# A change to a kernel

A Trainium2 kernel in raw Bass. Each change is traced through the code before it is run; then its result is given, and at the end why.

## The inputs

From the reference program:

~~~python
kernel_name = 'mk_adj_resnorm_d1_adj_r2_c05e53'
_drawn_inputs = setup_inputs
def setup_inputs(seed: int=0):
    np.random.seed(seed)
    _w = jnp.asarray
    def _rec_inputs():
        import jax
        import jax.numpy as jnp
        _gk = jax.random.key(seed)
        x = -0.0004039 + 1 * jax.random.normal(jax.random.fold_in(_gk, 1), (32, 256, 384), jnp.float32)
        _a = jax.random.bernoulli(jax.random.fold_in(_gk, 2), 0.03125, (32, 256, 256))
        _af = _a.astype(jnp.float32)
        adj = _af
        return (x, adj)
    x, adj = _rec_inputs()
    def _L0_gnn_setup():
        import jax, jax.numpy as jnp
        import numpy as np
        B, L, H = (8, 1024, 384)
        LN_EPS = 1e-12
        key = jax.random.key(seed)
        ks = jax.random.split(key, 10)
        hidden_state = jax.random.normal(ks[0], (B, L, H), dtype=jnp.float32)
        adjacency = jax.random.randint(ks[1], (B, L, L), 0, 2).astype(jnp.float32)
        bound = 1.0 / np.sqrt(H)
        W_left = jax.random.normal(ks[2], (H, H), dtype=jnp.float32) * np.sqrt(2.0 / (H + H))
        b_left = jax.random.uniform(ks[3], (H,), minval=-bound, maxval=bound, dtype=jnp.float32)
        W_self = jax.random.normal(ks[4], (H, H), dtype=jnp.float32) * np.sqrt(2.0 / (H + H))
        b_self = jax.random.uniform(ks[5], (H,), minval=-bound, maxval=bound, dtype=jnp.float32)
        W_right = jax.random.normal(ks[6], (H, H), dtype=jnp.float32) * np.sqrt(2.0 / (H + H))
        b_right = jax.random.uniform(ks[7], (H,), minval=-bound, maxval=bound, dtype=jnp.float32)
        gamma = jnp.ones((H,), dtype=jnp.float32)
        beta = jnp.zeros((H,), dtype=jnp.float32)
        return {'hidden_state': hidden_state, 'adjacency': adjacency, 'W_left': W_left, 'b_left': b_left, 'W_self': W_self, 'b_self': b_self, 'W_right': W_right, 'b_right': b_right, 'gamma': gamma, 'beta': beta}
    _L0_gnn_all = _L0_gnn_setup()
    _L0_gnn_in = {k: v for k, v in _L0_gnn_all.items() if k in ('W_left', 'b_left', 'W_self', 'b_self', 'W_right', 'b_right', 'gamma', 'beta')}
    del _L0_gnn_all
    return {'x': x, 'adj': adj, 'L0_gnn_W_left': _L0_gnn_in['W_left'], 'L0_gnn_b_left': _L0_gnn_in['b_left'], 'L0_gnn_W_self': _L0_gnn_in['W_self'], 'L0_gnn_b_self': _L0_gnn_in['b_self'], 'L0_gnn_W_right': _L0_gnn_in['W_right'], 'L0_gnn_b_right': _L0_gnn_in['b_right'], 'L0_gnn_gamma': _L0_gnn_in['gamma'], 'L0_gnn_beta': _L0_gnn_in['beta']}
def setup_inputs(seed=0):
    import zlib
    import numpy as np
    out = dict(_drawn_inputs(seed))
    spreads = {'L0_gnn_gamma': (1.0, 0.2), 'L0_gnn_beta': (0.0, 0.1)}
    factors = {'L0_gnn_b_self': 8.0}
    for name, (base, spread) in spreads.items():
        noise = np.random.default_rng([zlib.crc32(name.encode()), seed]).standard_normal(out[name].shape)
        drawn = base * np.exp(spread * noise) if base else spread * noise
        out[name] = jnp.asarray(drawn.astype(out[name].dtype))
    for name, factor in factors.items():
        out[name] = (out[name] * factor).astype(out[name].dtype)
    return out
~~~

## The kernel

This version passes the check below. Parts that the changes do not touch are left out, as marked.

~~~python
from contextlib import ExitStack
import concourse.bass as bass
from concourse import mybir
P = 128
UNROLL = 4
F32 = mybir.dt.float32
F32R = mybir.dt.float32r
ALU = mybir.AluOpType
ACT = mybir.ActivationFunctionType
AX = mybir.AxisListType.X
LN1_EPS = 1e-12
LN2_EPS = 1e-5
SUM_EPS = 1e-10
class Batch:
    def __init__(self, turn, u):
        self.turn, self.u = turn, u
        self.b = UNROLL * turn + u if isinstance(turn, int) else None
    def plus(self, d):
        return Batch(self.turn, self.u + d)
    def exists(self, batches):
        return self.b is None or 0 <= self.b < batches
    def n(self, per, c=0):
        return self.turn * (UNROLL * per) + (self.u * per + c)
    def slot(self, ring):
        return self.u % ring
    def loads(self, ring, c=0):
        return self.turn * (16 * UNROLL // ring) + 16 * (self.u // ring + c)
def every_batch(eng, batches, one):
    turns = batches // UNROLL
    for u in range(UNROLL):
        one(Batch(0, u))
    with eng.Fori(1, turns - 1) as turn:
        for u in range(UNROLL):
            one(Batch(turn, u))
    for u in range(UNROLL):
        one(Batch(turns - 1, u))
def gnn_resnorm(nc, x, x_t, adj, wt_left, b_left, wt_self, b_self, wt_right, b_right, gamma, beta, out):
    BATCHES, L, H = x.shape
    T = L // P
    C = H // P
# ... lines 41 to 49 stand in the diff
    ONE = H
    HE = H + 2
    R = 32
# ... lines 53 to 60 stand in the diff
            return ctx.enter_context(nc.sbuf_tensor(name, shape, dt))
        def psum(name, shape):
            return ctx.enter_context(nc.psum_tensor(name, shape, F32))
        def sem(name):
            return ctx.enter_context(nc.semaphore(name))
        ident = sb("ident", [P, P])
        zeros = sb("zeros", [P, HE], F32R)
        minus_half = sb("minus_half", [P, 2 * T])
        w_raw = [sb(f"w_raw{w}", [P, C, H]) for w in range(3)]
        w_hi = [sb(f"w_hi{w}", [P, C, H], F32R) for w in range(3)]
        w_lo = [sb(f"w_lo{w}", [P, C, H], F32R) for w in range(3)]
        bias = [sb(f"bias{w}", [P, HE]) for w in range(3)]
        gamma_sb = sb("gamma_sb", [P, H])
        beta_sb = sb("beta_sb", [P, H])
        x_sb = [sb(f"x_sb{i}", [P, T, H]) for i in range(UNROLL)]
        xt_sb = [sb(f"xt_sb{i}", [P, C, L]) for i in range(UNROLL)]
        adj_sb = [sb(f"adj_sb{i}", [P, T, L]) for i in range(UNROLL)]
        xt_hi = [sb(f"xt_hi{i}", [P, C, L], F32R) for i in range(UNROLL)]
        xt_lo = [sb(f"xt_lo{i}", [P, C, L], F32R) for i in range(UNROLL)]
# ... lines 80 to 85 left out
        delta = sb("delta", [P, T, L])
        on_diag = sb("on_diag", [P, T, P])
        turned = sb("turned", [P, Q * T * T * R])
        dt_raw = sb("dt_raw", [P, Q, T * T, R])
        cross_turned = sb("cross_turned", [P, Q * T * T * R])
        cross_raw = sb("cross_raw", [P, Q, T, T * R])
        dt_full = sb("dt_full", [P, 2, T * T, P], F32R)
# ... lines 93 to 104 left out
        normed = sb("normed", [P, T, H])
        scaled = sb("scaled", [P, T, H])
        shifted = sb("shifted", [P, T, H])
        ps_scores = [psum(f"ps_scores{i}", [P, T, L]) for i in range(2)]
        ps_proj = [psum(f"ps_proj{i}", [P, BANK]) for i in range(PBANKS)]
        ps_ctx = psum("ps_ctx", [P, T, BANK])
# ... lines 111 to 118 stand in the diff
        ident_ready = sem("ident_ready")
        minus_half_ready = sem("minus_half_ready")
        zeros_ready = sem("zeros_ready")
        ones_ready = sem("ones_ready")
        moments_ready = sem("moments_ready")
        w_hi_ready = sem("w_hi_ready")
        w_lo_ready = [sem(f"w_lo_ready{w}") for w in range(3)]
        banks_opened = sem("banks_opened")
        scores_ready = sem("scores_ready")
# ... lines 128 to 133 stand in the diff
        cross_loaded = sem("cross_loaded")
        proj_ready = sem("proj_ready")
        ctx_ready = sem("ctx_ready")
        xt_hi_ready = sem("xt_hi_ready")
        neg_max_ready = sem("neg_max_ready")
        exp_ready = sem("exp_ready")
        dt_hi_ready = sem("dt_hi_ready")
# ... lines 141 to 145 left out
        xt_lo_ready = sem("xt_lo_ready")
        delta_ready = sem("delta_ready")
        diag_ready = sem("diag_ready")
        dt_lo_ready = sem("dt_lo_ready")
# ... lines 150 to 157 left out
        stats2_ready = sem("stats2_ready")
# ... lines 159 to 172 left out
        x_rows = x.rearrange("b (t p) h -> b p t h", p=P)
        xt_rows = x_t.rearrange("b (c p) l -> b p c l", p=P)
        adj_rows = adj.rearrange("b (t p) m -> b p t m", p=P)
        out_rows = out.rearrange("b (t p) h -> b p t h", p=P)
        def bank(at, g):
            assert UNROLL * NG % PBANKS == 0
            return (at.u * NG + g) % PBANKS
        dt_dram = nc.dram_tensor("dt_dram", [P, Q * T * T * R], F32, kind="Internal")
        cross_dram = nc.dram_tensor("cross_dram", [P, Q * T * T * R], F32, kind="Internal")
        dt_rows, cross_rows = (d.rearrange("(a c) (q e) -> q c a e", c=R, q=Q) for d in (dt_dram, cross_dram))
        def last(at):
            return at.b == BATCHES - 1
        def order(at):
            return LAST_ORDER if last(at) else list(range(NG))
        block = ctx.enter_context(nc.Block())
        @block.sync
        def _(sp):
            def load(b, slot):
                sp.dma_start(x_sb[slot][:], x_rows[b]).then_inc(x_loaded[slot], 16)
                sp.dma_start(adj_sb[slot][:], adj_rows[b]).then_inc(adj_loaded[slot], 16)
# ... lines 193 to 202 stand in the diff
                sp.wait_ge(cross_turned_ready, at.n(1, 0))
                sp.dma_start(cross_dram[:], cross_turned[:]).then_inc(cross_stored, 16)
            def load_cross(at):
                sp.wait_ge(cross_stored, at.n(16, 0))
# ... lines 207 to 230 stand in the diff
                sp.dma_start(out_rows[at.n(1)], out_sb[at.slot(2)][:]).then_inc(stored[at.slot(2)], 16)
            def one(at):
                nxt, ahead, third = at.plus(1), at.plus(2), at.plus(3)
                if at.plus(-3).exists(BATCHES):
# ... lines 235 to 253 stand in the diff
            for b in (-3, -2):
                store(end.plus(b))
            final = end.plus(-1)
            for t in range(T):
                sp.wait_ge(out_ready, final.n(T, t + 1))
                if t == T - 1:
                    sp.wait_ge(last_half_ready, 1)
                sp.dma_start(out_rows[BATCHES - 1][:, t, :], out_sb[final.slot(2)][:, t, :]).then_inc(stored[final.slot(2)], 16)
            for i in range(2):
# ... lines 263 to 287 stand in the diff
                    for c in range(C):
                        mm = nc.tensor.matmul(ps_scores[at.slot(2)][:, t, :], xt(at, c, t * P, (t + 1) * P)[0], keys(xt(at, c, 0, L)[1]),
                                              start=(t == 0 and c == 0), stop=(c == C - 1), skip_group_check=True)
                mm.then_inc(cross_ready, 1)
            def squares(at):
                pe.wait_ge(cross_turned_ready, at.n(1, 0))
                for t in range(T):
                    for c in range(C):
                        mm = nc.tensor.matmul(ps_scores[at.slot(2)][:, t, :], xt(at, c, t * P, (t + 1) * P)[0], keys(xt(at, c, 0, L)[0]),
                                              start=False, stop=(c == C - 1), skip_group_check=True)
# ... lines 298 to 309 stand in the diff
                pe.wait_ge(ctx_seeded, at.n(T, t + 1))
                from_ = (dt_full, dt_left, dt_right)
                for which, blk, g in ATTEND[t]:
                    pe.wait_ge(proj_lo_ready, at.n(NSPLIT, g + 1))
                    hi, lo = (from_[which][:, half, blk, :] for half in range(2))
                    m_hi, m_lo = proj_hi[:, g, :], proj_lo[:, g, :]
                    for s, m in ((hi, m_hi), (hi, m_lo), (lo, m_hi)):
                        mm = nc.tensor.matmul(ps_ctx[:, t, 0:HE], s, m, start=False, stop=True, skip_group_check=True)
                mm.then_inc(ctx_ready, 1)
            pe.wait_ge(zeros_ready, 1)
            for to in (*(p[:, 0:HE] for p in ps_proj), *(ps_ctx[:, t, 0:HE] for t in range(T))):
                mm = nc.tensor.matmul(to, zeros[:, 0:P], zeros[:], start=True, stop=True)
            mm.then_inc(banks_opened, 1)
            pe.wait_ge(ident_ready, 1)
# ... lines 324 to 330 stand in the diff
                    squares(nxt)
                for i, g in enumerate(order(at)):
# ... lines 333 to 344 stand in the diff
            every_batch(pe, BATCHES, one)
        @block.scalar
        def _(act):
# ... lines 348 to 353 stand in the diff
                    nc.scalar.activation(ps_scores[at.slot(2)][:, t, :], ps_scores[at.slot(2)][:, t, :], ACT.Exp,
                                         bias=neg_max[:, t:t + 1], scale=-1.0,
# ... lines 356 to 366 stand in the diff
            def split_proj(at, g):
# ... lines 368 to 382 stand in the diff
                act.wait_ge(shift_ready, at.n(1, 1))
                for t in range(T):
                    nc.scalar.activation(normed[:, t, :], ps_ctx[:, t, 0:H], ACT.Identity, bias=shift[at.slot(2)][:, t:t + 1],
                                         scale=rstd[at.slot(2)][:, t:t + 1]).then_inc(normed_ready, 1)
            def outputs(at):
                nxt = at.plus(1).slot(2)
                act.wait_ge(shift_ready, at.n(1, 2))
                if at.plus(-2).exists(BATCHES):
                    act.wait_ge(stored[at.slot(2)], at.loads(2, 0))
                for t in range(T):
                    nc.scalar.activation(out_sb[at.slot(2)][:, t, :], y_sb[at.slot(2)][:, t, :], ACT.Identity,
# ... lines 394 to 426 stand in the diff
                seed_proj(at, 5)
                if last(at):
# ... lines 429 to 441 stand in the diff
                seed_ctx(at, 1)
                if nxt.exists(BATCHES):
                    seed_proj(nxt, 2)
                if second.exists(BATCHES) and not last(at):
                    outputs(second)
                if nxt.exists(BATCHES):
                    seed_proj(nxt, 3)
            every_batch(act, BATCHES, one)
            end = Batch(BATCHES // UNROLL, 0)
            outputs(end.plus(-2))
            final = end.plus(-1)
            y, to = y_sb[final.slot(2)], out_sb[final.slot(2)]
            rs, sh = rstd[end.slot(2)], shift[end.slot(2)]
            act.wait_ge(stored[final.slot(2)], final.loads(2, 0))
            for t, h in ((0, 0), (1, H // 2)):
                act.wait_ge(last_shift_ready, t + 1)
                nc.scalar.activation(to[:, t, h:H], y[:, t, h:H], ACT.Identity, bias=sh[:, T + t:T + t + 1],
                                     scale=rs[:, T + t:T + t + 1]).then_inc(out_ready, 1)
# ... lines 460 to 466 stand in the diff
                dve.wait_ge(cross_ready, at.n(1, 0))
                if at.b != 1:
                    dve.wait_ge(cross_stored, at.n(16, -16))
                nc.vector.transpose(cross_turned[:].rearrange("p (k t r) -> p t k r", t=T, r=R),
                                    ps_scores[at.slot(2)][:].rearrange("p t (k c) -> p t k c", c=R)
                                    ).then_inc(cross_turned_ready, 1)
            def finish_scores(at):
                if at.b != 0:
                    dve.wait_ge(cross_loaded, at.n(64, 0))
                dve.wait_ge(scores_ready, at.n(1, 1))
                nc.vector.memset(gate[:], 0.0)
                for t in range(T):
                    ps = ps_scores[at.slot(2)][:, t, :].rearrange("p (q e) -> p q e", q=Q)
                    other = cross_raw[:, :, t, :]
                    if at.b == 0:
                        other = zeros[:, 0:L].bitcast(F32).rearrange("p (q e) -> p q e", q=Q)
                    nc.vector.tensor_tensor_reduce(ps, ps, other, -SCALE, LARGEST, ALU.add, ALU.min, neg_max[:, t:t + 1]
                                                   ).then_inc(neg_max_ready, 1)
            def deltas(at):
                dve.wait_ge(adj_loaded[at.slot(UNROLL)], at.loads(UNROLL, 1))
                dve.wait_ge(exp_ready, at.n(T, T))
                for t in range(T):
                    d, a = (tile[:, t, :].rearrange("p (h q c) -> p h q c", q=Q, c=R) for tile in (delta, adj_sb[at.slot(UNROLL)]))
                    nc.vector.tensor_tensor(d, ps_scores[at.slot(2)][:, t, :].rearrange("p (q h c) -> p h q c", q=Q, c=R), a, ALU.mult
# ... lines 491 to 498 stand in the diff
                dve.wait_ge(delta_ready, at.n(T, T))
                for t in range(T):
                    nc.vector.scalar_tensor_tensor(on_diag[:, t, :], delta[:, t, t * P:(t + 1) * P], 1.0, ident[:],
                                                   ALU.mult, ALU.mult, accum_out=diag[at.slot(2)][:, t:t + 1]
                                                   ).then_inc(diag_ready, 1)
            def split_proj(at, g):
                dve.wait_ge(proj_hi_ready, at.n(NSPLIT, g + 1))
                nc.vector.tensor_tensor(proj_lo[:, g, 0:H], ps_proj[bank(at, g)][:, 0:H],
# ... lines 507 to 512 stand in the diff
            def context_stats(at, t):
                dve.wait_ge(ctx_ready, at.n(T, t + 1))
                nc.vector.bn_stats(stats1[:, t, :], ps_ctx[:, t, 0:H]).then_inc(stats1_ready, 1)
            def norm_variances(at):
                dve.wait_ge(stats1_ready, at.n(T, T))
                nc.vector.scalar_tensor_tensor(denom[:], z_sum[at.slot(2)][:], SUM_EPS, ps_ctx[:, :, ONE], ALU.mult, ALU.add
                                               ).then_inc(denom_ready, 1)
                for t in range(T):
                    nc.vector.bn_aggr(moments[:, t, :], stats1[:, t, :]).then_inc(moments1_ready, 1)
                dve.wait_ge(denom_ready, at.n(1, 1))
                nc.vector.scalar_tensor_tensor(eps[:, 0:T], denom[:], LN1_EPS, denom[:], ALU.mult, ALU.mult
                                               ).then_inc(eps_ready, 1)
            def norm_var_eps(at, moments1, moments2):
                dve.wait_ge(moments1_ready, moments1)
                if moments2 is not None:
                    dve.wait_ge(moments2_ready, moments2)
                dve.wait_ge(eps_ready, moments1_eps(at))
                nc.vector.tensor_tensor(var_eps[:], moments[:, :, 1], eps[:], ALU.add).then_inc(var_eps_ready, 1)
            def moments1_eps(at):
                return at.n(1, 1)
            def norm_shift(at):
                dve.wait_ge(rstd_ready, at.n(1, 1))
                nc.vector.scalar_tensor_tensor(shift[at.slot(2)][:], moments[:, :, 0], -1.0, rstd[at.slot(2)][:], ALU.mult, ALU.mult
                                               ).then_inc(shift_ready, 1)
            def residual(at, t):
                dve.wait_ge(shifted_ready[t], at.n(1, 1))
                if t == 0:
                    dve.wait_ge(x_loaded[at.slot(UNROLL)], at.loads(UNROLL, 1))
                nc.vector.scalar_tensor_tensor(y_sb[at.slot(2)][:, t, :], shifted[:, t, :], 0.0, x_sb[at.slot(UNROLL)][:, t, :],
                                               ALU.max, ALU.add).then_inc(y_ready, 1)
            def residual_stats(at, t):
                dve.wait_ge(y_ready, at.n(T, t + 1))
                nc.vector.bn_stats(stats2[:, t, :], y_sb[at.slot(2)][:, t, :]).then_inc(stats2_ready, 1)
# ... lines 546 to 554 stand in the diff
            nc.vector.memset(bias[SELF][:, ONE + 1:HE], 0.0).then_inc(ones_ready, 1)
            nc.vector.memset(proj_hi[:, :, ONE:ONE + 1].bitcast(F32), 1.0)
            nc.vector.memset(proj_hi[:, :, ONE + 1:HE].bitcast(F32), 0.0)
            nc.vector.memset(proj_lo[:, :, ONE:HE].bitcast(F32), 0.0)
# ... lines 559 to 618 stand in the diff
            own, nxt = final.slot(2), end.slot(2)
            def last_variance(t):
                dve.wait_ge(stats1_ready, final.n(T, t + 1))
                nc.vector.scalar_tensor_tensor(denom[:, t:t + 1], z_sum[own][:, t:t + 1], SUM_EPS, ps_ctx[:, t, ONE:ONE + 1],
# ... lines 623 to 629 left out
            def last_centre(t):
                nc.vector.scalar_tensor_tensor(scaled[:, t, :], ps_ctx[:, t, 0:H], moments[:, t, 0:1], gamma_sb[:],
                                               ALU.subtract, ALU.mult).then_inc(last_scaled_ready, 1)
            def last_residual(t):
# ... lines 634 to 640 left out
                dve.wait_ge(stats2_ready, final.n(T, t + 1))
# ... lines 642 to 651 left out
            dve.wait_ge(moments2_ready, second.n(T, T))
# ... lines 653 to 657 left out
            dve.wait_ge(x_loaded[final.slot(UNROLL)], final.loads(UNROLL, 1))
# ... lines 659 to 672 left out
            nc.vector.tensor_scalar(out_sb[own][:, 1, 0:H // 2], y_sb[own][:, 1, 0:H // 2], rstd[nxt][:, T + 1:T + 2],
                                    shift[nxt][:, T + 1:T + 2], ALU.mult, ALU.add).then_inc(last_half_ready, 1)
        @block.gpsimd
        def _(pool):
            nc.gpsimd.memset(ident[:], 0.0).then_inc(ident_zeroed, 1)
            nc.gpsimd.memset(minus_half[:], -0.5).then_inc(minus_half_ready, 1)
            pool.wait_ge(ident_zeroed, 1)
# ... lines 680 to 688 stand in the diff
                    for to, sign in ((dt_left, 1), (dt_right, -1)):
                        nc.gpsimd.affine_select(out=to[:, :, t, :], in_=dt_full[:, :, (T + 1) * t, :].bitcast(F32), compare_op=ALU.is_gt,
                                                fill=0.0, base=0, pattern=[[0, 2], [-sign, P]], channel_multiplier=sign
# ... lines 692 to 701 left out
            def one(at):
                before = at.plus(-1)
                if before.exists(BATCHES):
                    power(before)
                pool.wait_ge(dt_lo_ready, at.n(1, 1))
# ... lines 707 to 716 left out
            for i, (to, k) in enumerate(((rstd[0], T), (rstd[1], 1), (rstd[0], T + 1))):
                pool.wait_ge(last_var_ready, i + 1)
                nc.gpsimd.tensor_tensor(to[:, k:k + 1], var_eps[:, k:k + 1], minus_half[:, k:k + 1], ALU.pow).then_inc(last_rstd_ready, 1)
# ... lines 720 to 738 left out
~~~

## The check

Each version is built for the chip and then run in the instruction-level simulator with its race detector on. The run must end, and the outputs must be finite and agree with the reference within bounds. A version can fail by a data race, a semaphore race, a deadlock, NaN or inf, wrong values, a read of memory that it has not written, or a refusal by the build. The simulator fills memory that was never written with NaN and refuses most reads of bytes that still belong to an earlier tile.

## Change 1, to the kernel above

~~~diff
--- before.py
+++ after.py
@@ -41,9 +41,9 @@
     assert T == 2 and C == 3 and BATCHES % UNROLL == 0
     SCALE = 1.0 / float(H) ** 0.5
     LEFT, RIGHT, SELF = range(3)
-    WARM_UP = 16
+    WARM_UP = 4
     LARGEST = 3.0e38
-    GROUPS = [(LEFT, 0), (RIGHT, 0), (LEFT, 1), (RIGHT, 1), (SELF, 0), (SELF, 1)]
+    GROUPS = [(LEFT, 0), (LEFT, 1), (RIGHT, 0), (RIGHT, 1), (SELF, 0), (SELF, 1)]
     NG, NSPLIT, PBANKS = 6, 4, 4
     LAST_ORDER = [0, 1, 2, 4, 3, 5]
     BANK = 512
@@ -53,8 +53,8 @@
     Q = P // R
     FULL, MASK_LEFT, MASK_RIGHT = range(3)
     ATTEND = [
-        [(MASK_LEFT, 0, 0), (MASK_RIGHT, 0, 1), (FULL, 1, 2)],
-        [(FULL, 2, 1), (MASK_LEFT, 1, 2), (MASK_RIGHT, 1, 3)],
+        [(MASK_LEFT, 0, 0), (MASK_RIGHT, 0, 2), (FULL, 1, 1)],
+        [(FULL, 2, 2), (MASK_LEFT, 1, 1), (MASK_RIGHT, 1, 3)],
     ]
     with ExitStack() as ctx:
         def sb(name, shape, dt=F32):
@@ -111,8 +111,9 @@
         x_loaded = [sem(f"x_loaded{i}") for i in range(UNROLL)]
         xt_loaded = [sem(f"xt_loaded{i}") for i in range(UNROLL)]
         adj_loaded = [sem(f"adj_loaded{i}") for i in range(UNROLL)]
-        w_loaded = [sem(f"w_loaded{w}") for w in range(3)]
-        biases_loaded = sem("biases_loaded")
+        first_xt_loaded = [sem(f"first_xt_loaded{c}") for c in range(C - 1)] + [xt_loaded[0]]
+        w_loaded = [[sem(f"w_loaded{w}_{c}") for c in range(C)] for w in range(3)]
+        bias_loaded = [sem(f"bias_loaded{w}") for w in range(3)]
         vectors_loaded = sem("vectors_loaded")
         stored = [sem(f"stored{i}") for i in range(2)]
         ident_zeroed = sem("ident_zeroed")
@@ -128,6 +129,8 @@
         turned_ready = sem("turned_ready")
         turned_stored = sem("turned_stored")
         dt_loaded = sem("dt_loaded")
+        first_dt_ready = sem("first_dt_ready")
+        ctx_opened = sem("ctx_opened")
         cross_ready = sem("cross_ready")
         cross_turned_ready = sem("cross_turned_ready")
         cross_stored = sem("cross_stored")
@@ -193,10 +196,10 @@
             def load_xt(b, slot):
                 sp.dma_start(xt_sb[slot][:], xt_rows[b]).then_inc(xt_loaded[slot], 16)
             def store_turned(at):
-                sp.wait_ge(turned_ready, at.n(1, 1))
+                sp.wait_ge(turned_ready, at.n(1, 0))
                 sp.dma_start(dt_dram[:], turned[:]).then_inc(turned_stored, 16)
             def load_turned(at):
-                sp.wait_ge(turned_stored, at.n(16, 16))
+                sp.wait_ge(turned_stored, at.n(16, 0))
                 for q in range(Q):
                     sp.dma_start(dt_raw[q * R:(q + 1) * R].rearrange("p a k r -> p a (k r)"), dt_rows[q]).then_inc(dt_loaded, 16)
             def store_cross(at):
@@ -207,24 +210,30 @@
                 for q in range(Q):
                     sp.dma_start(cross_raw[q * R:(q + 1) * R].rearrange("p a h e -> p a (h e)"), cross_rows[q]
                                  ).then_inc(cross_loaded, 16)
-            sp.dma_start(xt_sb[0][:], xt_rows[0]).then_inc(xt_loaded[0], 16)
+            w_rows = [wt.rearrange("(c p) e -> p c e", p=P) for wt in (wt_left, wt_right, wt_self)]
             biases = (b_left, b_right, b_self)
-            for w, wt in ((LEFT, wt_left), (RIGHT, wt_right), (SELF, wt_self)):
-                sp.dma_start(w_raw[w][:], wt.rearrange("(c p) e -> p c e", p=P)).then_inc(w_loaded[w], 16)
-                if w == LEFT:
-                    for v in range(3):
-                        sp.dma_start(bias[v][:, 0:H], biases[v].partition_broadcast(P)).then_inc(biases_loaded, 16)
-                    sp.dma_start(adj_sb[0][:], adj_rows[0]).then_inc(adj_loaded[0], 16)
-                    load_xt(1, 1)
+            def load_weight(w):
+                for c in range(C):
+                    sp.dma_start(w_raw[w][:, c, :], w_rows[w][:, c, :]).then_inc(w_loaded[w][c], 16)
+            def load_bias(w):
+                sp.dma_start(bias[w][:, 0:H], biases[w].partition_broadcast(P)).then_inc(bias_loaded[w], 16)
+            for c in range(C):
+                sp.dma_start(xt_sb[0][:, c, :], xt_rows[0][:, c, :]).then_inc(first_xt_loaded[c], 16)
+            load_weight(LEFT)
+            load_bias(LEFT)
+            sp.dma_start(adj_sb[0][:], adj_rows[0]).then_inc(adj_loaded[0], 16)
+            load_weight(RIGHT)
+            load_bias(RIGHT)
+            load_xt(1, 1)
+            load_weight(SELF)
+            load_bias(SELF)
+            load_xt(2, 2)
+            sp.dma_start(adj_sb[1][:], adj_rows[1]).then_inc(adj_loaded[1], 16)
             for to, vector in ((gamma_sb, gamma), (beta_sb, beta)):
                 sp.dma_start(to[:], vector.partition_broadcast(P)).then_inc(vectors_loaded, 16)
-            load_xt(2, 2)
+            first = Batch(0, 0)
+            store_cross(first.plus(1))
             sp.dma_start(x_sb[0][:], x_rows[0]).then_inc(x_loaded[0], 16)
-            load(1, 1)
-            first = Batch(0, 0)
-            store_turned(first)
-            load_turned(first)
-            store_cross(first.plus(1))
             load_cross(first.plus(1))
             def store(at):
                 sp.wait_ge(out_ready, at.n(T, T))
@@ -235,19 +244,23 @@
                     store(at.plus(-3))
                 if third.exists(BATCHES):
                     if at.plus(-1).exists(BATCHES):
-                        sp.wait_ge(xt_lo_ready, at.n(1, 0))
+                        sp.wait_ge(xt_lo_ready, at.n(1, C - 1))
                     load_xt(third.n(1), third.slot(UNROLL))
+                if at.b == 0:
+                    store_cross(ahead)
+                    load_cross(ahead)
+                    sp.dma_start(x_sb[1][:], x_rows[1]).then_inc(x_loaded[1], 16)
                 if ahead.exists(BATCHES):
                     if at.plus(-2).exists(BATCHES):
                         sp.wait_ge(y_ready, at.n(T, -T))
                     load(ahead.n(1), ahead.slot(UNROLL))
                 if nxt.exists(BATCHES):
                     store_turned(nxt)
-                if ahead.exists(BATCHES):
+                if ahead.exists(BATCHES) and at.b != 0:
                     store_cross(ahead)
                 if nxt.exists(BATCHES):
                     load_turned(nxt)
-                if ahead.exists(BATCHES):
+                if ahead.exists(BATCHES) and at.b != 0:
                     load_cross(ahead)
             every_batch(sp, BATCHES, one)
             end = Batch(BATCHES // UNROLL, 0)
@@ -263,25 +276,33 @@
                 sp.wait_ge(stored[i], 16 * (BATCHES // 2 + (T - 1 if i == final.slot(2) else 0)))
         @block.tensor
         def _(pe):
-            def product(to, pairs, seeded):
-                passes = [(s[i], m[j]) for s, m in pairs for i, j in ((0, 0), (0, 1), (1, 0))]
-                for k, (stationary, moving) in enumerate(passes):
-                    mm = nc.tensor.matmul(to, stationary, moving, start=(k == 0 and not seeded),
-                                          stop=(k == len(passes) - 1), skip_group_check=seeded)
-                return mm
             def xt(at, c, a, b):
                 par = at.slot(UNROLL)
                 return xt_hi[par][:, c, a:b], xt_lo[par][:, c, a:b]
-            def scores(at):
-                pe.wait_ge(xt_lo_ready, at.n(1, 1))
-                for t in range(T):
-                    mm = product(ps_scores[at.slot(2)][:, t, :],
-                                 [(xt(at, c, t * P, (t + 1) * P), [keys(m) for m in xt(at, c, 0, L)]) for c in range(C)], False)
+            def first_scores(at):
+                for c in range(C):
+                    pe.wait_ge(xt_lo_ready, c + 1)
+                    for t in range(T):
+                        hi, lo = xt(at, c, t * P, (t + 1) * P)
+                        k_hi, k_lo = (keys(m) for m in xt(at, c, 0, L))
+                        for i, (stationary, moving) in enumerate(((hi, k_hi), (hi, k_lo), (lo, k_hi))):
+                            mm = nc.tensor.matmul(ps_scores[at.slot(2)][:, t, :], stationary, moving, start=(c == 0 and t == 0 and i == 0),
+                                                  stop=(c == C - 1 and i == 2), skip_group_check=True)
                 mm.then_inc(scores_ready, 1)
+            def first_turn(at):
+                pe.wait_ge(delta_ready, T)
+                for t in range(T):
+                    for h in range(T):
+                        k = T * t + h
+                        mm = nc.tensor.transpose(ps_ctx[:, 1, k * P:(k + 1) * P], delta[:, t, h * P:(h + 1) * P], ident[:])
+                mm.then_inc(first_dt_ready, 1)
+            def open_context(at):
+                pe.wait_ge(dt_lo_ready, 1)
+                nc.tensor.matmul(ps_ctx[:, 1, 0:HE], zeros[:, 0:P], zeros[:], start=True, stop=True).then_inc(ctx_opened, 1)
             def keys(tile):
                 return tile.rearrange("p (h q c) -> p q h c", q=Q, c=R)
             def cross(at):
-                pe.wait_ge(xt_lo_ready, at.n(1, 1))
+                pe.wait_ge(xt_lo_ready, at.n(1, C))
                 if at.b != 1:
                     pe.wait_ge(delta_ready, at.n(T, -T))
                 for t in range(T):
@@ -298,12 +319,15 @@
                 mm.then_inc(scores_ready, 1)
             def project(at, g):
                 w, t = GROUPS[g]
-                if at.b == 0 and t == 0:
-                    pe.wait_ge(w_lo_ready[w], 1)
                 pe.wait_ge(proj_seeded, at.n(NG, g + 1))
-                product(ps_proj[bank(at, g)][:, 0:H],
-                        [(xt(at, c, t * P, (t + 1) * P), (w_hi[w][:, c, :], w_lo[w][:, c, :])) for c in range(C)],
-                        True).then_inc(proj_ready, 1)
+                for c in range(C):
+                    if at.b == 0 and t == 0:
+                        pe.wait_ge(w_lo_ready[w], c + 1)
+                    hi, lo = xt(at, c, t * P, (t + 1) * P)
+                    for stationary, moving in ((hi, w_hi), (hi, w_lo), (lo, w_hi)):
+                        mm = nc.tensor.matmul(ps_proj[bank(at, g)][:, 0:H], stationary, moving[w][:, c, :], start=False, stop=True,
+                                              skip_group_check=True)
+                mm.then_inc(proj_ready, 1)
             def attend(at, t):
                 if t == 0:
                     pe.wait_ge(triangles_ready, at.n(2 * T, 2 * T))
@@ -324,7 +348,7 @@
             for _ in range(WARM_UP):
                 nc.tensor.transpose(ps_scores[1][:, 0, 0:P], ident[:], ident[:])
             first = Batch(0, 0)
-            scores(first)
+            first_scores(first)
             def one(at):
                 nxt, ahead = at.plus(1), at.plus(2)
                 if at.b != 0 and nxt.exists(BATCHES):
@@ -333,12 +357,16 @@
                     project(at, g)
                     if i == 3 and last(at):
                         attend(at, 0)
+                    if at.b == 0 and g == 1:
+                        first_turn(at)
                     if at.b == 0 and g == 3:
                         cross(nxt)
-                    if at.b == 0 and g == 4:
-                        squares(nxt)
-                    if g == 4 and ahead.exists(BATCHES):
+                    if g == 4 and at.b != 0 and ahead.exists(BATCHES):
                         cross(ahead)
+                if at.b == 0:
+                    open_context(at)
+                    squares(nxt)
+                    cross(ahead)
                 if not last(at):
                     attend(at, 0)
                 attend(at, 1)
@@ -348,6 +376,13 @@
             def split_xt(at):
                 act.wait_ge(xt_loaded[at.slot(UNROLL)], at.loads(UNROLL, 1))
                 nc.scalar.activation(xt_hi[at.slot(UNROLL)][:], xt_sb[at.slot(UNROLL)][:], ACT.Copy).then_inc(xt_hi_ready, 1)
+            def split_first_xt():
+                for c in range(C):
+                    act.wait_ge(first_xt_loaded[c], 16)
+                    nc.scalar.activation(xt_hi[0][:, c, :], xt_sb[0][:, c, :], ACT.Copy).then_inc(xt_hi_ready, 1)
+            def split_weight(w, c):
+                act.wait_ge(w_loaded[w][c], 16)
+                nc.scalar.activation(w_hi[w][:, c, :], w_raw[w][:, c, :], ACT.Copy).then_inc(w_hi_ready, 1)
             def exps(at):
                 act.wait_ge(neg_max_ready, at.n(T, T))
                 for t in range(T):
@@ -356,11 +391,15 @@
                                          accum_out=z_sum[at.slot(2)][:, t:t + 1]).then_inc(exp_ready, 1)
             def seed_proj(at, g):
                 w, _ = GROUPS[g]
+                if at.b == 0 and g == PBANKS:
+                    act.wait_ge(bias_loaded[w], 16)
                 if g >= PBANKS:
                     act.wait_ge(proj_lo_ready, at.n(NSPLIT, g - PBANKS + 1))
                 elif at.b != 0 and g + 2 < NSPLIT:
                     act.wait_ge(proj_lo_ready, at.n(NSPLIT, g + 2 + 1 - NSPLIT))
-                elif at.b != 0:
+                elif at.b == 0:
+                    act.wait_ge(bias_loaded[w], 16)
+                else:
                     act.wait_ge(ctx_seeded, at.n(T, g + 2 + 1 - NSPLIT - T))
                 to = HE if w == SELF else H
                 nc.scalar.activation(ps_proj[bank(at, g)][:, 0:to], bias[w][:, 0:to], ACT.Copy).then_inc(proj_seeded, 1)
@@ -368,15 +407,20 @@
                 act.wait_ge(proj_ready, at.n(NG, order(at).index(g) + 1))
                 nc.scalar.activation(proj_hi[:, g, 0:H], ps_proj[bank(at, g)][:, 0:H], ACT.Copy).then_inc(proj_hi_ready, 1)
             def split_delta(at):
-                act.wait_ge(dt_loaded, at.n(64, 64))
-                if at.b != 0:
+                if at.b == 0:
+                    act.wait_ge(first_dt_ready, 1)
+                    nc.scalar.activation(dt_full[:, 0, :, :].rearrange("p k e -> p (k e)"), ps_ctx[:, 1, :], ACT.Copy).then_inc(dt_hi_ready, 1)
+                else:
+                    act.wait_ge(dt_loaded, at.n(64, 0))
                     act.wait_ge(ctx_ready, at.n(T, 0))
-                nc.scalar.activation(dt_full[:, 0, :, :].rearrange("p k (a r) -> p k a r", a=Q),
-                                     dt_raw[:].rearrange("p a k r -> p k a r"), ACT.Copy).then_inc(dt_hi_ready, 1)
+                    nc.scalar.activation(dt_full[:, 0, :, :].rearrange("p k (a r) -> p k a r", a=Q),
+                                         dt_raw[:].rearrange("p a k r -> p k a r"), ACT.Copy).then_inc(dt_hi_ready, 1)
             def seed_ctx(at, t):
                 act.wait_ge(proj_ready, at.n(NG, order(at).index(NSPLIT + t) + 1))
                 if t == 0:
                     act.wait_ge(diag_ready, at.n(T, T))
+                if t == 1 and at.b == 0:
+                    act.wait_ge(ctx_opened, 1)
                 nc.scalar.activation(ps_ctx[:, t, 0:HE], ps_proj[bank(at, NSPLIT + t)][:, 0:HE], ACT.Copy,
                                      scale=diag[at.slot(2)][:, t:t + 1]).then_inc(ctx_seeded, 1)
             def normalise(at):
@@ -394,33 +438,48 @@
                                          bias=shift[nxt][:, T + t:T + t + 1], scale=rstd[nxt][:, T + t:T + t + 1]
                                          ).then_inc(out_ready, 1)
             first = Batch(0, 0)
-            split_xt(first)
+            split_first_xt()
+            for c in range(C):
+                split_weight(LEFT, c)
             act.wait_ge(banks_opened, 1)
             act.wait_ge(ones_ready, 1)
-            act.wait_ge(w_loaded[LEFT], 16)
-            nc.scalar.activation(w_hi[LEFT][:], w_raw[LEFT][:], ACT.Copy).then_inc(w_hi_ready, 1)
-            act.wait_ge(biases_loaded, 3 * 16)
-            for g in range(PBANKS):
+            for g in range(2):
                 seed_proj(first, g)
-            for w in (RIGHT, SELF):
-                act.wait_ge(w_loaded[w], 16)
-                nc.scalar.activation(w_hi[w][:], w_raw[w][:], ACT.Copy).then_inc(w_hi_ready, 1)
             exps(first)
+            for c in range(C):
+                split_weight(RIGHT, c)
+            for g in range(2, PBANKS):
+                seed_proj(first, g)
+            for g in range(2):
+                split_proj(first, g)
             split_xt(first.plus(1))
+            split_weight(SELF, 0)
+            seed_proj(first, 4)
+            for c in range(1, C):
+                split_weight(SELF, c)
+            seed_proj(first, 5)
+            split_delta(first)
             split_xt(first.plus(2))
+            for g in range(2, NSPLIT):
+                split_proj(first, g)
+            for t in range(T):
+                seed_ctx(first, t)
+            for g in range(2):
+                seed_proj(first.plus(1), g)
+            exps(first.plus(1))
+            for g in range(2, PBANKS):
+                seed_proj(first.plus(1), g)
+            split_xt(first.plus(3))
             def one(at):
                 nxt, third = at.plus(1), at.plus(3)
                 before, second = at.plus(-1), at.plus(-2)
                 if at.b == 0:
-                    split_proj(at, 0)
-                    split_delta(at)
-                else:
-                    split_delta(at)
-                    split_proj(at, 0)
-                if before.exists(BATCHES):
-                    normalise(before)
+                    return
+                split_delta(at)
+                split_proj(at, 0)
+                normalise(before)
                 split_proj(at, 1)
-                if at.b != 0 and nxt.exists(BATCHES):
+                if nxt.exists(BATCHES):
                     exps(nxt)
                 seed_proj(at, 4)
                 split_proj(at, 2)
@@ -429,13 +488,10 @@
                     outputs(second)
                     seed_ctx(at, 0)
                 split_proj(at, 3)
-                if at.b == 0:
-                    exps(nxt)
-                if nxt.exists(BATCHES):
-                    seed_proj(nxt, 0)
                 if not last(at):
                     seed_ctx(at, 0)
                 if nxt.exists(BATCHES):
+                    seed_proj(nxt, 0)
                     seed_proj(nxt, 1)
                 if third.exists(BATCHES):
                     split_xt(third)
@@ -460,7 +516,7 @@
         @block.vector
         def _(dve):
             def split_xt(at):
-                dve.wait_ge(xt_hi_ready, at.n(1, 1))
+                dve.wait_ge(xt_hi_ready, at.n(1, C))
                 nc.vector.tensor_tensor(xt_lo[at.slot(UNROLL)][:], xt_sb[at.slot(UNROLL)][:],
                                         xt_hi[at.slot(UNROLL)][:].bitcast(F32), ALU.subtract).then_inc(xt_lo_ready, 1)
             def turn_cross(at):
@@ -491,8 +547,8 @@
                                             ).then_inc(delta_ready, 1)
             def turn(at):
                 dve.wait_ge(delta_ready, at.n(T, T))
-                if at.b != 0:
-                    dve.wait_ge(turned_stored, at.n(16, 0))
+                if at.b != 1:
+                    dve.wait_ge(turned_stored, at.n(16, -16))
                 nc.vector.transpose(turned[:].rearrange("p (q k r) -> p k q r", q=Q, k=T * T),
                                     delta[:].rearrange("p t (h q c) -> p (t h) q c", q=Q, c=R)).then_inc(turned_ready, 1)
             def diagonal(at):
@@ -507,6 +563,10 @@
                                         proj_hi[:, g, 0:H].bitcast(F32), ALU.subtract).then_inc(proj_lo_ready, 1)
             def split_delta(at):
                 dve.wait_ge(dt_hi_ready, at.n(1, 1))
+                if at.b == 0:
+                    lo, hi = (dt_full[:, half, :, :].rearrange("p k e -> p (k e)") for half in (1, 0))
+                    nc.vector.tensor_tensor(lo, ps_ctx[:, 1, :], hi.bitcast(F32), ALU.subtract).then_inc(dt_lo_ready, 1)
+                    return
                 lo, hi = (dt_full[:, half, :, :].rearrange("p k (a r) -> p k a r", a=Q) for half in (1, 0))
                 nc.vector.tensor_tensor(lo, dt_raw[:].rearrange("p a k r -> p k a r"), hi.bitcast(F32),
                                         ALU.subtract).then_inc(dt_lo_ready, 1)
@@ -546,9 +606,9 @@
             def residual_moments(at):
                 for t in range(T):
                     nc.vector.bn_aggr(moments[:, T + t, :], stats2[:, t, :]).then_inc(moments2_ready, 1)
-            def split_weight(w):
-                dve.wait_ge(w_hi_ready, w + 1)
-                nc.vector.tensor_tensor(w_lo[w][:], w_raw[w][:], w_hi[w][:].bitcast(F32), ALU.subtract
+            def split_weight(w, c):
+                dve.wait_ge(w_hi_ready, C * w + c + 1)
+                nc.vector.tensor_tensor(w_lo[w][:, c, :], w_raw[w][:, c, :], w_hi[w][:, c, :].bitcast(F32), ALU.subtract
                                         ).then_inc(w_lo_ready[w], 1)
             nc.vector.memset(zeros[:].bitcast(F32), 0.0).then_inc(zeros_ready, 1)
             nc.vector.memset(bias[SELF][:, ONE:ONE + 1], 1.0)
@@ -559,60 +619,68 @@
             nc.vector.memset(eps[:], LN2_EPS)
             nc.vector.memset(moments[:], 1.0).then_inc(moments_ready, 1)
             first = Batch(0, 0)
-            split_xt(first)
-            split_weight(LEFT)
-            split_weight(RIGHT)
+            for c in range(C):
+                dve.wait_ge(xt_hi_ready, c + 1)
+                nc.vector.tensor_tensor(xt_lo[0][:, c, :], xt_sb[0][:, c, :], xt_hi[0][:, c, :].bitcast(F32), ALU.subtract
+                                        ).then_inc(xt_lo_ready, 1)
+            split_weight(LEFT, 0)
             finish_scores(first)
+            for c in range(1, C):
+                split_weight(LEFT, c)
             dve.wait_ge(moments_ready, 1)
             deltas(first)
-            turn(first)
+            for c in range(C):
+                split_weight(RIGHT, c)
+            for g in range(2):
+                split_proj(first, g)
+            split_xt(first.plus(1))
             dve.wait_ge(ident_ready, 1)
             diagonal(first)
-            split_xt(first.plus(1))
+            turn_cross(first.plus(1))
+            split_delta(first)
             split_xt(first.plus(2))
+            for g in range(2, NSPLIT):
+                split_proj(first, g)
+            finish_scores(first.plus(1))
+            turn_cross(first.plus(2))
+            deltas(first.plus(1))
+            turn(first.plus(1))
+            diagonal(first.plus(1))
+            split_xt(first.plus(3))
             def one(at):
                 before, second = at.plus(-1), at.plus(-2)
                 nxt, ahead, third = at.plus(1), at.plus(2), at.plus(3)
-                if before.exists(BATCHES):
-                    context_stats(before, 1)
-                    norm_variances(before)
-                    norm_var_eps(before, before.n(T, T), second.n(T, T) if second.exists(BATCHES) else None)
-                    split_delta(at)
-                    norm_shift(before)
+                if at.b == 0:
+                    context_stats(at, 0)
+                    return
+                context_stats(before, 1)
+                norm_variances(before)
+                norm_var_eps(before, before.n(T, T), second.n(T, T) if second.exists(BATCHES) else None)
+                split_delta(at)
+                norm_shift(before)
                 split_proj(at, 0)
-                if at.b == 0:
-                    split_delta(at)
-                    for g in range(1, NSPLIT):
-                        split_proj(at, g)
-                    turn_cross(nxt)
                 if nxt.exists(BATCHES):
                     finish_scores(nxt)
-                if at.b != 0:
-                    split_proj(at, 1)
+                split_proj(at, 1)
                 if nxt.exists(BATCHES):
                     deltas(nxt)
                     turn(nxt)
-                if at.b != 0:
-                    split_proj(at, 2)
-                    if not last(at):
-                        split_proj(at, 3)
-                if before.exists(BATCHES):
-                    residual(before, 0)
-                    residual_stats(before, 0)
+                split_proj(at, 2)
+                if not last(at):
+                    split_proj(at, 3)
+                residual(before, 0)
+                residual_stats(before, 0)
                 if ahead.exists(BATCHES):
                     turn_cross(ahead)
-                if before.exists(BATCHES):
-                    residual(before, 1)
-                    residual_stats(before, 1)
+                residual(before, 1)
+                residual_stats(before, 1)
                 if nxt.exists(BATCHES):
                     diagonal(nxt)
                 if third.exists(BATCHES):
                     split_xt(third)
-                if before.exists(BATCHES):
-                    dve.wait_ge(stats2_ready, before.n(T, T))
+                dve.wait_ge(stats2_ready, before.n(T, T))
                 context_stats(at, 0)
-                if before.exists(BATCHES):
-                    residual_moments(before)
+                residual_moments(before)
             every_batch(dve, BATCHES, one)
             end = Batch(BATCHES // UNROLL, 0)
             final, second = end.plus(-1), end.plus(-2)
@@ -680,9 +748,10 @@
             nc.gpsimd.affine_select(out=ident[:], in_=ident[:], compare_op=ALU.not_equal, fill=1.0, base=0,
                                     pattern=[[-1, P]], channel_multiplier=1).then_inc(ident_ready, 1)
             pool.wait_ge(minus_half_ready, 1)
-            pool.wait_ge(w_hi_ready, SELF + 1)
-            nc.gpsimd.tensor_tensor(w_lo[SELF][:], w_raw[SELF][:], w_hi[SELF][:].bitcast(F32), ALU.subtract
-                                    ).then_inc(w_lo_ready[SELF], 1)
+            for c in range(C):
+                pool.wait_ge(w_hi_ready, C * SELF + c + 1)
+                nc.gpsimd.tensor_tensor(w_lo[SELF][:, c, :], w_raw[SELF][:, c, :], w_hi[SELF][:, c, :].bitcast(F32), ALU.subtract
+                                        ).then_inc(w_lo_ready[SELF], 1)
             pool.wait_ge(vectors_loaded, 2 * 16)
             def triangles(at):
                 for t in range(T):
~~~

### Trace

1. The diff in order.
- Constants: `WARM_UP` 16 to 4; `GROUPS` and `ATTEND` renumbered (`proj_hi`, `proj_lo` indices).
- Semaphores: `first_xt_loaded`, `w_loaded[w][c]`, `bias_loaded[w]`, `first_dt_ready`, `ctx_opened`.
- SP: loads split by chunk; turned counts shifted by one batch; batch 2's cross store and load moved ahead; `x_sb[1]` loaded later.
- PE: `first_scores` by chunk, `first_turn` into `ps_ctx[:, 1]`, `open_context`, new batch-0 order.
- ACT: chunked splits, long prologue, `one(0)` returns, `seed_proj(nxt, 0)` moved.
- DVE: counts with C, `turn` skips batch 0, `split_delta(0)` from PSUM, long prologue.
- Pool: `w_lo[SELF]` by chunk.

2. Renumbering. New groups: g0 LEFT0, g1 LEFT1, g2 RIGHT0, g3 RIGHT1. Old context 0 used g 0, 1, 2 = LEFT0, RIGHT0, LEFT1; new uses 0, 2, 1, the same operands. Old context 1 used RIGHT0, LEFT1, RIGHT1; new 2, 1, 3 is the same. `LAST_ORDER` runs 0, 1, 2, 4 before `attend(at, 0)`, whose largest group is 2. Consistent.

3. Chunk counts. Batch 0 adds 3 to `xt_hi_ready` and `xt_lo_ready`, each later batch 1, so the total after b is b+3, equal to `at.n(1, C)`. SP's `at.n(1, C - 1)` is b+2, so batch b-1 is finished, whose slot batch b+3 takes. At b=1 that is 3, all chunks of batch 0. `xt_loaded[0]` gets 16 from chunk 2 alone and 32 with batch 4, matching `loads`. `w_hi_ready` comes from ACT in order LEFT, RIGHT, SELF: DVE waits 1..6, Pool 7..9, PE waits c+1 on each `w_lo_ready[w]`.

4. First scores. `ps_scores[0]` holds 2*256*4 = 2048 bytes, one bank. Does one `start` suffice? It clears the bank's bits, t=0 overwrites; t=1's first matmul finds its bits clear and overwrites, later ones add. This is the one-start idiom of the Trainium skill's PSUM page.

5. First turn. `ps_ctx[:, 1, k * P:(k + 1) * P]`, k = 0..3, fills 512 columns, one bank. Is the layout that of the DRAM route? There `turned` is 32x32-transposed and reassembled so that `dt_raw[(q c), a, k, r]` holds delta row (a r), column (q c) of block k = (t h). The PE transpose puts delta row on the column and key on the partition for k = `T * t + h`. Identical. Nothing accumulates across the transposes, so their bit clears are harmless. `ident_ready` and `delta_ready` 2 precede it.

6. Could those clears ruin the context sums? Bits on `ps_ctx[:, 1]` change after `banks_opened`. `open_context` issues zeros with `start=True` over 0:HE, setting them again at value zero. It waits `dt_lo_ready` 1, after DVE's PSUM read, which itself waits `dt_hi_ready` after ACT's read. `seed_ctx(0, 1)` waits `ctx_opened`. PE, ACT, DVE, PE, ACT take the bank in turn; no collision. Bank 0 of `ps_ctx` is not touched by the detour.

7. Is `delta` overwritten while PE reads it? `deltas(1)` follows DVE's wait on `dt_hi_ready`, which follows `first_dt_ready`. The same wait orders `dt_full`. Closed.

8. Projection seeds. Batch 0: g0 and g1 wait LEFT bias, g2 and g3 RIGHT, g4 SELF plus `proj_lo_ready` 1, g5 `proj_lo_ready` 2 (banks 0, 1). Batch 1 starts at bank 6%4 = 2: g0 waits 3, g1 waits 4, g2 waits `ctx_seeded` 1 (bank 0), g3 waits 2 (bank 1). The moved `seed_proj(nxt, 0)` keeps seed order 0..5. `bias[SELF]` columns ONE.. are covered by `ones_ready`.

9. Turned counts without batch 0. `turned_ready` totals b, `turned_stored` 16b, `dt_loaded` 64b. SP waits n(1,0), n(16,0); ACT waits n(64,0); `turn(2)` waits 16, batch 1's store. `store_turned(2)` overwrites `dt_dram` only after `turn(2)`, behind `split_delta(1)`, which needed `dt_loaded` 64. Consistent.

10. Prologue deadlock. DVE: x lows, LEFT0, `finish_scores(0)` (PE needs only the x lows), LEFT 1 and 2, `deltas(0)` (ACT `exps(0)`), RIGHT lows, proj 0 and 1 (PE g0, g1), `split_xt(1)`, diagonal, `turn_cross(1)`. PE's `cross(1)` comes after g3, needing RIGHT lows and `xt_lo_ready` 4, both earlier. `split_delta(0)` needs ACT past seed 5, needing `proj_lo_ready` 2, already given. ACT then does `split_xt(2)`, proj 2 and 3, and `seed_ctx`, which needs PE g4, g5 (Pool's SELF lows) and `open_context` (`dt_lo_ready` 1). PE then runs `squares(1)` and `cross(2)` with `xt_lo_ready` 5, before `attend`. No cycle up to here.

11. SP against that. `store_cross(1)` waits `cross_turned_ready` 1 after all input loads those engines need. `load_cross(1)` feeds `finish_scores(1)`. In `one(0)`, `load_xt(3)` goes out first; `store_cross(2)` waits 2, from `turn_cross(2)`, which sits behind `finish_scores(1)` with its `cross_loaded` 64. So neither `cross_dram` nor `cross_raw` is rewritten under a reader; `cross_turned` is guarded by `cross_stored` 16. `turn(1)` needs `exps(1)`, which needs only `neg_max_ready` 4 and earlier ACT work, then `adj_loaded[1]`, issued in the prologue. `x_sb[1]` is loaded after `load_cross(2)` and read in DVE's `one(2)`.

12. Are scores slots safe? `cross(2)` writes `ps_scores[0]` after `delta_ready` 4-2 = 2; `cross(3)` in `one(1)` waits 4. `squares(2)` waits `cross_turned_ready` 2. `neg_max` is rewritten by `finish_scores(1)` only after `deltas(0)` waited `exp_ready` 2.

13. Hand-over to b=1. DVE `one(0)` does `context_stats(0, 0)`; `one(1)` does t=1, variances with `second` absent, then `split_delta(1)` after ACT's `ctx_ready` 2 and `dt_loaded` 64. ACT's `normalise(0)` follows its own split, so `norm_shift(0)` can come. In the Fori `at.b` is None, so the b==0 branches stay off. The last batch is guarded by `exists` and `last` as before. Lines 559 to 618 and Pool's omitted body are partly unseen; the printed counts need nothing from them.

14. Legality. The ACT copy and DVE subtract read one PSUM tensor and write F32R in SBUF; Pool touches only SBUF. SBUF does not grow; twelve semaphores are added.

15. Weighing. No fault followed from any step. The riskiest new access is the detour through `ps_ctx[:, 1]`; `pe.wait_ge(dt_lo_ready, 1)` with `act.wait_ge(ctx_opened, 1)` closes it. The forecast is that the version passes.

Verdict before the run: it passes the check (chance of passing: 88 in 100).

### Result

The version passed the check. It also gave the right result on a Trainium2 chip.

## Why change 1 passed

A near version failed with a data race:

~~~text
RaceCondition: Single-core race (core 0)
WRITE(cross_dram) without proper synchronization with prior op READ(cross_dram) that updates cross_loaded to 16, but this WRITE only waited on cross_loaded >= 0. Both are SDMA packets (numbered per (queue, engine) ring, over the whole run, in the order their producers registered them): prior is packets on HWDGE queue of SP (qSPDynamicHW) engines 0,1,2,3,4,5,6,7,8,9,10,11,12,13,14,15 (#23 on engine 0); current is packets on HWDGE queue of SP (qSPDynamicHW) engines 0,1,2,3,4,5,6,7,8,9,10,11,12,13,14,15 (#28 on engine 0): the two DMAs spray these bytes over their engines differently (or the simul [cut]
[cut]
~~~

From that version to this one:

~~~diff
--- before.py
+++ after.py
@@ -642,6 +642,6 @@
             for g in range(2, NSPLIT):
                 split_proj(first, g)
+            finish_scores(first.plus(1))
             turn_cross(first.plus(2))
-            finish_scores(first.plus(1))
             deltas(first.plus(1))
             turn(first.plus(1))
~~~

The riskiest place is the single `cross_dram` buffer, now used for batch 1 and batch 2 close together. On SP, `load_cross(first.plus(1))` reads it, and `store_cross(ahead)` for batch 2 then overwrites it. That store waits only on `cross_turned_ready` 2, never on `cross_loaded`. By the Trainium skill's DMA page, two DMAs are not ordered by sharing a queue; only the full completion count shows that the first has landed.

The order comes through DVE. `finish_scores(first.plus(1))` holds `dve.wait_ge(cross_loaded, at.n(64, 0))`, which is 64, all four quarter loads. `turn_cross(first.plus(2))` stands after it, and its increment brings `cross_turned_ready` to 2. So the store follows the finished reads.

The near version put `turn_cross(first.plus(2))` first. It waits for `cross_ready` 2 and `cross_stored` 16, neither of which shows that the batch-1 loads are done. The message says just that: the write to `cross_dram` "only waited on cross_loaded >= 0" after a read taking `cross_loaded` to 16. The pair is likely the first quarter load of batch 1 against the store of batch 2. The failure is a simulator result; the near version on a chip is not run, though the DMA page makes the hazard real there.

The `ps_ctx[:, 1]` detour is closed separately by `dt_lo_ready` and `ctx_opened`.

The trace in hindsight. Step 11 decided it: it put `turn_cross(2)` "behind `finish_scores(1)` with its `cross_loaded` 64", the exact order the near version breaks. Step 15 ranked the `ps_ctx[:, 1]` detour above it; no run shows a version without the detour's waits. One remark in step 13 is false: it calls lines 559 to 618 partly unseen, but the diff's hunk from line 559 prints all sixty of them. Step 13 did lean on the parts of Pool's body that are left out; the passing run settles that they hold no fault the check can see, and the chip run gave the right result.

To carry over. When a prologue brings forward a store into a reused DRAM buffer, follow its semaphore wait back to a full-count wait on the earlier loads from that buffer. That wait may sit on another engine, where swapping two calls removes it.
